# Two attention layers followed by a routed mixture-of-experts layer

A Trainium2 kernel in raw Bass, and a series of changes to it. Each change is traced through the code, then its result is given.

The kernel gives each of five engines its own instruction stream, and named semaphores, raised by an instruction when it completes and awaited elsewhere, order the streams against each other. The sync engine loads most inputs and weights and stores the result; the tensor engine does the projections, attention and expert matmuls into PSUM banks; scalar, vector and gpsimd copy, normalise, route and split weights into high and low parts. The 32 experts run as 16 pairs: gate and up products rotate over five PSUM regions, clipped values over four `gu_clip` slots, hidden values over four `h` slots and their transposes over three `hT` slots. Pairs 1 to 4 use the raw gate and up weights, later pairs a two-part split held in the eight slots of `gu_w`. All down projections accumulate in `bY`, which the vector engine copies to `x_sb` once `y_done` reaches 17.

## The inputs

The reference program's inputs, by name, type and shape:

~~~text
x: float32 [4, 32, 256]
ctx_512: float32 [4, 512, 64]
L0_xattn_Wq: float32 [256, 256]
L0_xattn_Wkv_expand: float32 [512, 64]
L0_xattn_Wout: float32 [256, 256]
L0_attn_Wq: float32 [256, 256]
L0_attn_bq: float32 [256]
L0_attn_Bq: float32 [16, 256]
L0_attn_Aq: float32 [256, 16]
L0_attn_Wk: float32 [256, 256]
L0_attn_bk: float32 [256]
L0_attn_Bk: float32 [16, 256]
L0_attn_Ak: float32 [256, 16]
L0_attn_Wv: float32 [256, 256]
L0_attn_bv: float32 [256]
L0_attn_Bv: float32 [16, 256]
L0_attn_Av: float32 [256, 16]
L0_attn_Wo: float32 [256, 256]
L0_attn_bo: float32 [256]
L0_attn_Bo: float32 [16, 256]
L0_attn_Ao: float32 [256, 16]
L0_ffn_router_w: float32 [32, 256]
L0_ffn_expert_bias: float32 [32]
L0_ffn_gate_w: float32 [32, 128, 256]
L0_ffn_up_w: float32 [32, 128, 256]
L0_ffn_down_w: float32 [32, 256, 128]
L0_ffn_shared_gate_w: float32 [128, 256]
L0_ffn_shared_up_w: float32 [128, 256]
L0_ffn_shared_down_w: float32 [256, 128]
~~~

## The kernel

This version passes the check below. Parts that the changes do not touch are left out, as marked.

~~~python
from contextlib import ExitStack
import concourse.bass as bass
from concourse import mybir
F32 = mybir.dt.float32
BF16 = mybir.dt.bfloat16
F32R = mybir.dt.float32r
ALU = mybir.AluOpType
ACT = mybir.ActivationFunctionType
AX_X = mybir.AxisListType.X
B, S, D, L = 4, 32, 256, 64
T = B * S
DC = D // 128
NH, HD = 16, 16
G = 4
NG = NH // G
V1 = HD + 1
R = 16
LORA_SCALE = 8.0 / R
SM_SCALE = HD ** -0.5
E, I, K = 32, 128, 4
CLIP = 7.0
WARM = 9
EPS = 1e-5
PAIRS = E // 2
GU = 4 * I
PAIR = DC * GU + 2 * D
SLOTS = 8
RAW = 8
WHOLE = 4
LAST = 8
FIRST = PAIRS - LAST
DN_DVE = 3
HI_LO = ((0, 0), (0, 1), (1, 0))
SENTINEL = 3e38
TINY = 1e-30
IDENT, HMASK = 0, 128
CONSTS = HMASK + G
XWO, NEGIDENT = 0, DC * D
BIASQ = NEGIDENT + 128
BIASK, BIASV, BIASO, EBIAS = BIASQ + 2, BIASQ + 4, BIASQ + 6, BIASQ + 8
ROUTER = EBIAS + E
SMALL = ROUTER + DC * E
ONES, BO = 0, T
def raw_slot(p):
    return p if p < RAW else (p - WHOLE) % RAW
def build(nc, x, consts, mask, small, ctx_kv, x_wq, lora, rows, attn_w, shared_w, moe_w, out):
    with ExitStack() as ctx:
        def sb(name, shape, dt=F32):
            return ctx.enter_context(nc.sbuf_tensor(name, shape, dt))
        def pb(name):
            return ctx.enter_context(nc.psum_tensor(name, [128, 512], F32))
        def pb2(name):
            return ctx.enter_context(nc.psum_tensor(name, [128, 2, 512], F32))
        def sem(name):
            return ctx.enter_context(nc.semaphore(name))
        consts_sb = sb("consts_sb", [128, CONSTS])
        x_sb = sb("x_sb", [T, D])
        mask_sb = sb("mask_sb", [T, 128 + G * S], BF16)
        small_sb = sb("small_sb", [128, SMALL])
# ... lines 60 to 63 left out
        aw_sb = sb("aw_sb", [128, 4, DC * D])
        shared_sb = sb("shared_sb", [128, DC * 2 * I + D])
        gu_raw = sb("gu_raw", [128, RAW, DC * GU])
        gu_w = sb("gu_w", [128, SLOTS, 2, DC * GU], F32R)
        dn_w = sb("dn_w", [128, PAIRS * 2 * D])
        def dn_part(i, w):
            at = i % 2 * 2 * D
            return gu_w[:, (FIRST + i // 2) % SLOTS, w, at:at + 2 * D]
        ident = consts_sb[:, IDENT:IDENT + 128]
        hmask = consts_sb[:, HMASK:HMASK + G]
        xwo = small_sb[:, XWO:XWO + DC * D].rearrange("p (c n) -> p c n", c=DC)
        negident = small_sb[:, NEGIDENT:NEGIDENT + 128]
        minus_mean = sb("minus_mean", [128, 128])
        stats = sb("stats", [T, 3, 6])
        moments = sb("moments", [T, 3, 2])
        var_eps = sb("var_eps", [T, 3])
        rstd = sb("rstd", [T, 3])
        clip_at = sb("clip_at", [T, 2])
        inv_sqrt_power = sb("inv_sqrt_power", [T, 1])
        ln_floor = sb("ln_floor", [T, 1])
        xc = sb("xc", [T, D])
        xcT = sb("xcT", [128, DC, T])
        xnT = sb("xnT", [128, DC, T])
        xfT = sb("xfT", [128, DC, T])
        lora_v = sb("lora_v", [128, DC, D])
        bo_centred = sb("bo_centred", [128, DC])
        wo_sum = sb("wo_sum", [128, DC])
        wo_mean = sb("wo_mean", [128, DC])
        woc = sb("woc", [128, DC, D])
        qT = sb("qT", [128, 2, DC, T])
        k_heads = sb("k_heads", [128, DC, G, T])
        v_heads = sb("v_heads", [128, B, NG, G, V1])
        row_max = sb("row_max", [T, 2, DC, 2, G])
        shifted = sb("shifted", [T, 2, 2 * G * S])
        probs = sb("probs", [T, 2, 2 * G * S])
# ... lines 99 to 101 left out
        heads_outT = sb("heads_outT", [128, 2, DC, T])
        warm_sb = sb("warm_sb", [128, 128], BF16)
        logits_sb = sb("logits_sb", [T, E])
        abs_logits = sb("abs_logits", [T, E])
# ... lines 106 to 115 left out
        score2 = sb("score2", [T, E + 1])
        key = sb("key", [T, E + K])
        top8 = sb("top8", [T, 8])
        replaced = sb("replaced", [T, E + K])
        weight = sb("weight", [T, E + 1])
        weight_sum = sb("weight_sum", [T, 2])
        gate = sb("gate", [T, E])
        gu_clip = sb("gu_clip", [T, 4, 2, 2, I])
        h = sb("h", [T, 4, 2, I])
        hT = sb("hT", [128, 3, 2, T])
        hT_parts = sb("hT_parts", [128, 3, 2, 2, T], F32R)
        xnT_parts = sb("xnT_parts", [128, 2, DC, T], F32R)
        bE, bXT0, bXT1, bY = (pb(n) for n in ("bE", "bXT0", "bXT1", "bY"))
        bP = (pb2("bP0"), pb2("bP1"))
        bXT = (bXT0, bXT1)
        bLora = (bXT0, bXT1, bY, bE)
        bBO = bP[1][:, 1, 0:DC]
        bRB = bP[0][:, 0]
        bLogits, bShared = bXT1, bXT0
        bHT = (bXT1, bXT0)
        bGU = (bP[0][:, 0], bP[0][:, 1], bP[1][:, 0], bP[1][:, 1], bE)
        ld = {n: sem("ld_" + n) for n in ("x", "consts", "mask", "small", "ctx", "xwq", "lora", "rows", "aw_kq", "aw_vo", "shared")}
        ld_gu = [sem(f"ld_gu{p}") for p in range(PAIRS)]
        ld_dn = [sem(f"ld_dn{p}") for p in range(PAIRS)]
        zeroed = sem("zeroed")
        powers_set = sem("powers_set")
        warm_set = sem("warm_set")
        xc_psum = sem("xc_psum")
        xc0_ready = sem("xc0_ready")
        xc1_ready = sem("xc1_ready")
        xc_ready = sem("xc_ready")
        ln_step = sem("ln_step")
        mean_ready = sem("mean_ready")
        var_ready = sem("var_ready")
# ... lines 150 to 217 left out
        def _(sp):
            for name, dst, src in (("x", x_sb[:], x), ("xwq", xwq_sb[:], x_wq), ("mask", mask_sb[:], mask), ("lora", lora_sb[:], lora),
                                   ("aw_kq", aw_sb[:, 0:2], attn_w[:, 0:2]), ("small", small_sb[:], small),
                                   ("aw_vo", aw_sb[:, 2:4], attn_w[:, 2:4]), ("rows", rows_sb[:], rows)):
                sp.dma_start(dst, src).then_inc(ld[name], 16)
            def load_gu(p):
                if p >= RAW + WHOLE:
                    sp.wait_ge(gu_ready, p - RAW - WHOLE + 2)
                elif p >= RAW:
                    for c in range(DC):
                        sp.wait_ge(gu_lo_ready[c], p - RAW + 1)
                sp.dma_start(gu_raw[:, raw_slot(p)], moe_w[:, p * PAIR:p * PAIR + DC * GU]).then_inc(ld_gu[p], 16)
            def load_dn(p):
                sp.dma_start(dn_w[:, p * 2 * D:(p + 1) * 2 * D], moe_w[:, p * PAIR + DC * GU:(p + 1) * PAIR]
                             ).then_inc(ld_dn[p], 16)
            load_gu(WHOLE)
            load_gu(WHOLE + 1)
            load_gu(WHOLE + 2)
            load_gu(0)
            sp.dma_start(shared_sb[:], shared_w).then_inc(ld["shared"], 16)
            for p in range(1, WHOLE):
                load_gu(p)
            load_gu(WHOLE + 3)
            for p in range(WHOLE):
                load_dn(p)
            for p in range(RAW, PAIRS):
                load_gu(p)
                load_dn(p - RAW + WHOLE)
            for p in range(PAIRS - RAW + WHOLE, PAIRS):
                load_dn(p)
            sp.wait_ge(fin, 1)
            sp.dma_start(out, x_sb[:]).then_inc(stored, 16)
            sp.wait_ge(stored, 16)
        @block.gpsimd
        def _(pool):
            nc.gpsimd.memset(minus_mean[:], -1.0 / D).then_inc(powers_set, 1)
            nc.gpsimd.memset(inv_sqrt_power[:], -0.5).then_inc(powers_set, 1)
            nc.gpsimd.memset(ln_floor[:], 2.0 ** -64).then_inc(powers_set, 1)
            nc.gpsimd.memset(v_heads[:], 0.0).then_inc(zeroed, 1)
            nc.gpsimd.memset(key[:, E:E + K], SENTINEL).then_inc(zeroed, 1)
            nc.gpsimd.memset(score2[:, E:E + 1], 2e-20).then_inc(zeroed, 1)
            pool.wait_ge(zeroed, 3)
            for j in range(G):
                nc.gpsimd.memset(v_heads[j * S:(j + 1) * S, :, :, j, HD], 1.0).then_inc(zeroed, 1)
            pool.wait_ge(zeroed, 3 + G)
            pool.wait_ge(powers_set, 3)
            def inverse_sqrt(n):
                pool.wait_ge(var_ready, n + 1)
                nc.gpsimd.tensor_tensor(rstd[:, n:n + 1], var_eps[:, n:n + 1], inv_sqrt_power[:], ALU.pow
                                        ).then_inc(rstd_ready[n], 1)
            inverse_sqrt(0)
            pool.wait_ge(ld["aw_vo"], 16)
            for c in range(DC):
                cols = slice(c * D, (c + 1) * D)
                pool.wait_ge(lora_v_ready, c + 1)
                nc.gpsimd.tensor_tensor(aw_sb[:, 2, cols], aw_sb[:, 2, cols], lora_v[:, c], ALU.add
                                        ).then_inc(v_merged, 1)
            inverse_sqrt(1)
            pool.wait_ge(shift_ready, 2 * DC)
            def gu_low(p, c):
                pool.wait_ge(gu_hi_ready, p - WHOLE + 1)
                cols = slice(c * GU, (c + 1) * GU)
                nc.gpsimd.tensor_tensor(gu_w[:, p % SLOTS, 1, cols], gu_raw[:, raw_slot(p), cols],
                                        gu_w[:, p % SLOTS, 0, cols], ALU.subtract).then_inc(gu_lo_ready[c], 1)
            for p in range(WHOLE, PAIRS):
                for c in range(DC):
                    if (p, c) == (WHOLE + 2, 0):
                        inverse_sqrt(2)
                        pool.wait_ge(gate_ready, 1)
                    gu_low(p, c)
            for i in range(DN_DVE, LAST):
                pool.wait_ge(dn_hi_ready, i + 1)
                at = (FIRST + i) * 2 * D
                nc.gpsimd.tensor_tensor(dn_part(i, 1), dn_w[:, at:at + 2 * D], dn_part(i, 0), ALU.subtract
                                        ).then_inc(dn_lo_pool_ready, 1)
        @block.tensor
        def _(pe):
            aw = [aw_sb[:, m].rearrange("p (c n) -> p c n", c=DC) for m in range(4)]
            def merge_lora(m, c):
                r = slice(32 * m, 32 * m + R)
                nc.tensor.matmul(bLora[m][:, c * D:(c + 1) * D], lora_sb[r, c * 128:(c + 1) * 128], lora_sb[r, D:],
                                 start=True, stop=True).then_inc(lora_psum[m], 1)
            def project_T(which, c, w, x_t, done):
                for k in range(DC):
                    last = nc.tensor.matmul(bP[c][:, which, 0:T], w[:, k, c * 128:(c + 1) * 128], x_t[:, k, :],
                                            start=(k == 0), stop=(k == DC - 1))
                last.then_inc(done, 1)
            def values(bank, x_t, w, chunks, batches):
                for b in batches:
                    for k in range(chunks):
                        for j in range(G):
                            last = nc.tensor.matmul(
                                bank[j * S:(j + 1) * S, b * NG * HD:(b + 1) * NG * HD],
                                x_t(k)[:, b * S:(b + 1) * S],
                                w(k).rearrange("p (n j d) -> p n j d", j=G, d=HD)[:, :, j, :],
                                start=(k == 0), stop=(k == chunks - 1), skip_group_check=True)
                return last
            def scores(a, c):
                for g in range(2):
                    r = slice(64 * g, 64 * g + 64)
                    if a == 0:
                        nc.tensor.matmul(bP[c][:, g, 0:128], mask_sb[:, 0:128], mask_sb[:, 128:],
                                         start=True, stop=False, skip_group_check=True)
                for b in range(B):
                    for g in range(2):
                        r = slice(64 * g, 64 * g + 64)
                        nc.tensor.matmul(bP[c][b * S:(b + 1) * S, g, 0:G * S], qT[r, a, c, b * S:(b + 1) * S],
                                         k_heads[r, c, :, b * S:(b + 1) * S],
                                         start=(a == 1), stop=True, skip_group_check=True).then_inc(scores_ready, 1)
            def transpose_probs(a, c):
                pe.wait_ge(exp_ready, 2 * a + c + 1)
                for g in range(2):
                    last = nc.tensor.transpose(bP[c][:, 0, g * T:(g + 1) * T],
                                               probs[:, c, g * G * S:(g + 1) * G * S], ident)
                last.then_inc(probsT_psum, 1)
            def attend(a, c):
                for g in range(2):
                    for b in range(B):
                        last = nc.tensor.matmul(bP[c][b * S:(b + 1) * S, 1, g * G * V1:(g + 1) * G * V1],
                                                probsT[:, c, g, b * S:(b + 1) * S], v_heads[:, b, 2 * c + g],
                                                start=True, stop=True, skip_group_check=True)
                last.then_inc(pv_ready, 1)
            def transpose_heads(a, c):
                pe.wait_ge(heads_ready, 2 * a + c + 1)
                nc.tensor.transpose(bP[c][:, 0, 0:T], heads_out[:, a, c * 128:(c + 1) * 128], ident
                                    ).then_inc(headsT_psum, 1)
            def add_to_y(a, k, w):
                return nc.tensor.matmul(bY[:, 0:D], heads_outT[:, a, k, :], w[:, k, :],
                                        start=False, stop=(k == DC - 1), skip_group_check=True)
            def add_to_xt(a, k, w, c):
                return nc.tensor.matmul(bXT[c][:, 0:T], w[:, k, c * 128:(c + 1) * 128], heads_outT[:, a, k, :],
                                        start=False, stop=(k == DC - 1), skip_group_check=True)
            pe.wait_ge(warm_set, 1)
            for _ in range(WARM):
                nc.tensor.matmul(bE[:], warm_sb[:], warm_sb[:].unsqueeze(1).to_broadcast([128, 4, 128]),
                                 start=True, stop=True)
            pe.wait_ge(ld["ctx"], 16)
            for c in range(DC):
                nc.tensor.matmul(bP[c][:, 0, 0:T], ctx_sb[0:L, T + c * 128:T + (c + 1) * 128],
                                 ctx_sb[0:L, 0:T], start=True, stop=True).then_inc(k_psum, 1)
            pe.wait_ge(ld["consts"], 16)
            pe.wait_ge(xc_ready, 1)
            for c in range(DC):
                nc.tensor.transpose(bP[c][:, 1, 0:T], xc[:, c * 128:(c + 1) * 128], ident).then_inc(xc_psum, 1)
            values(bY, lambda k: ctx_sb[L:2 * L, 0:T], lambda k: ctx_sb[L:2 * L, T:T + D], 1, range(B)
                   ).then_inc(v_psum, 1)
# ... lines 364 to 394 left out
            def add_x_to_xt(c):
                nc.tensor.matmul(bXT[c][:, 0:T], x_sb[:, c * 128:(c + 1) * 128], ident, start=True, stop=False,
                                 skip_group_check=True)
# ... lines 398 to 406 left out
            for c in range(DC):
                nc.tensor.matmul(bXT[c][:, 0:T], moments[:, 1, 0:1].to_broadcast([T, 128]), negident,
                                 start=False, stop=True, skip_group_check=True).then_inc(xt_psum, 1)
            pe.wait_ge(rstd_ready[1], 1)
            nc.tensor.matmul(bRB[:, 0:T], rstd[:, 1:2].to_broadcast([T, 128]), ident, start=True, stop=True
                             ).then_inc(rb_psum, 1)
            nc.tensor.matmul(bBO, ident, small_sb[:, BIASO:BIASO + DC], start=True, stop=False)
            for k in range(DC):
                last = nc.tensor.matmul(bBO, minus_mean[:],
                                        small_sb[:, BIASO + k:BIASO + k + 1].to_broadcast([128, DC]),
                                        start=False, stop=(k == DC - 1))
            last.then_inc(bo_psum, 1)
            def values_part(batches):
                return values(bE, lambda k: xnT[:, k, :], lambda k: aw[2][:, k, :], DC, batches)
# ... lines 421 to 458 left out
            def gate_up_whole(n, k):
                return nc.tensor.matmul(bGU[n % 5][:, 0:GU], xfT[:, k, :], gu_raw[:, raw_slot(n - 1), k * GU:(k + 1) * GU],
                                        start=(k == 0), stop=(k == DC - 1))
            def gate_up(n):
                if n > 5:
                    pe.wait_ge(h_ready, n - 4)
                for k in range(DC):
                    if n <= WHOLE:
                        pe.wait_ge(ld_gu[n - 1], 16)
                        last = gate_up_whole(n, k)
                    else:
                        pe.wait_ge(gu_lo_ready[k], n - WHOLE)
                        for a, w in HI_LO:
                            last = nc.tensor.matmul(bGU[n % 5][:, 0:GU], xnT_parts[:, a, k, :],
                                                    gu_w[:, (n - 1) % SLOTS, w, k * GU:(k + 1) * GU],
                                                    start=(k == 0 and a == w == 0), stop=(k == DC - 1 and a == 1))
                last.then_inc(gu_ready, 1)
            def transpose_h(n, width=2):
                pe.wait_ge(h_ready, n + 1)
                if n >= 2:
                    pe.wait_ge(hT_ready, n - 1)
                if n - 2 > FIRST:
                    pe.wait_ge(hT_low_ready, n - 2 - FIRST)
                for e in range(width):
                    last = nc.tensor.transpose(bHT[n % 2][:, e * T:(e + 1) * T], h[:, n % 4, e, :], ident)
                last.then_inc(hT_psum, 1)
            def down(n):
                if n <= FIRST:
                    pe.wait_ge(ld_dn[n - 1], 16)
                    pe.wait_ge(hT_ready, n + 1)
                    for e in range(2):
                        at = (n - 1) * 2 * D + e * D
                        last = nc.tensor.matmul(bY[:, 0:D], hT[:, n % 3, e, :], dn_w[:, at:at + D],
                                                start=False, stop=False, skip_group_check=True)
                else:
                    i = n - 1 - FIRST
                    if i < DN_DVE:
                        pe.wait_ge(dn_lo_dve_ready, i + 1)
                    else:
                        pe.wait_ge(dn_lo_pool_ready, i - DN_DVE + 1)
                    pe.wait_ge(hT_low_ready, i + 1)
                    for e in range(2):
                        for a, w in HI_LO:
                            last = nc.tensor.matmul(bY[:, 0:D], hT_parts[:, n % 3, a, e, :],
                                                    dn_part(i, w)[:, e * D:(e + 1) * D], start=False,
                                                    stop=(n == PAIRS and e == a == 1), skip_group_check=True)
                last.then_inc(y_done, 1)
            pe.wait_ge(ld_gu[0], 16)
            pe.wait_ge(xf0_ready, 1)
            gate_up_whole(1, 0)
            pe.wait_ge(xf1_ready, 1)
            for k in range(DC):
                last = nc.tensor.matmul(bLogits[:, 0:E], xfT[:, k, :], small_sb[:, ROUTER + k * E:ROUTER + (k + 1) * E],
                                        start=(k == 0), stop=(k == DC - 1))
            last.then_inc(logits_ready, 1)
            gate_up_whole(1, 1).then_inc(gu_ready, 1)
            pe.wait_ge(ld["shared"], 16)
            for k in range(DC):
                last = nc.tensor.matmul(bShared[:, 0:2 * I], xfT[:, k, :], shared_sb[:, k * 2 * I:(k + 1) * 2 * I],
                                        start=(k == 0), stop=(k == DC - 1))
            last.then_inc(gu_ready, 1)
            for n in range(2, WHOLE + 1):
                gate_up(n)
            pe.wait_ge(xt_lo_ready, 1)
            gate_up(WHOLE + 1)
            transpose_h(0, width=1)
            transpose_h(1)
            for n in range(2, PAIRS + 1):
                if n + 4 <= PAIRS:
                    gate_up(n + 4)
                transpose_h(n)
                if n == 2:
                    pe.wait_ge(ln_step, 3)
                    nc.tensor.matmul(bY[:, 0:D], hT[:, 0, 0, :], shared_sb[:, DC * 2 * I:], start=False, stop=False,
                                     skip_group_check=True).then_inc(y_done, 1)
                else:
                    down(n - 2)
            down(PAIRS - 1)
            down(PAIRS)
        @block.scalar
        def _(act):
            act.dma_start(ctx_sb[:], ctx_kv).then_inc(ld["ctx"], 16)
            act.dma_start(consts_sb[:], consts).then_inc(ld["consts"], 16)
            nc.scalar.preload_act_table_set("natural_log_exp_and_others")
            def exp_half(a, c):
                act.wait_ge(shift_ready, 2 * a + c + 1)
                if (a, c) == (0, 0):
                    act.wait_ge(rstd_ready[0], 1)
                nc.scalar.activation(probs[:, c], shifted[:, c], ACT.Exp, scale=(SM_SCALE if a else rstd[:, 0:1])
                                     ).then_inc(exp_ready, 1)
            def copy_v(j, src):
                r = slice(j * S, (j + 1) * S)
                return nc.scalar.activation(v_heads[r, :, :, j, 0:HD],
                                            src[r, 0:D].rearrange("p (b n d) -> p b n d", n=NG, d=HD), ACT.Copy)
            def copy_probsT(a):
                act.wait_ge(probsT_psum, 2 * a + 2)
                nc.scalar.activation(probsT[:, 1], bP[1][:, 0, 0:DC * T], ACT.Copy).then_inc(probsT_act_ready, 1)
            def copy_lora_v(c):
                act.wait_ge(lora_psum[2], DC)
                nc.scalar.activation(lora_v[:, c], bY[:, c * D:(c + 1) * D], ACT.Copy, scale=LORA_SCALE
                                     ).then_inc(lora_v_ready, 1)
            def gu_high(p):
                act.wait_ge(ld_gu[p], 16)
                if p - WHOLE >= SLOTS:
                    act.wait_ge(gu_ready, p - SLOTS + 2)
                nc.scalar.activation(gu_w[:, p % SLOTS, 0], gu_raw[:, raw_slot(p)], ACT.Copy).then_inc(gu_hi_ready, 1)
# ... lines 565 to 570 left out
            for c in range(DC):
                act.wait_ge(q_psum, c + 1)
                nc.scalar.activation(qT[:, 0, c], bP[c][:, 1, 0:T], ACT.Copy).then_inc(q_ready, 1)
            copy_v(1, bY).then_inc(v_act_ready, 1)
            exp_half(0, 0)
            exp_half(0, 1)
# ... lines 577 to 629 left out
            def silu_unit(n):
                act.wait_ge(clip_ready, n + 1)
                width = 2 if n else 1
                bank = bGU[n % 5] if n else bShared
                dst = bank[:, 0:width * 2 * I].rearrange("p (e w i) -> p e w i", e=width, w=2)[:, :, 0, :]
                nc.scalar.activation(dst, gu_clip[:, n % 4, 0:width, 0, :], ACT.Silu, scale=rstd[:, 2:3]
                                     ).then_inc(silu_ready, 1)
            def hT_unit(n, width=2):
                act.wait_ge(hT_psum, n + 1)
                dst = hT[:, n % 3, 0:width] if n <= FIRST else hT_parts[:, n % 3, 0]
                nc.scalar.activation(dst, bHT[n % 2][:, 0:width * T], ACT.Copy).then_inc(hT_ready, 1)
            def dn_high(i):
                p = FIRST + i
                act.wait_ge(ld_dn[p], 16)
                act.wait_ge(gu_ready, FIRST + i // 2 + 2)
                nc.scalar.activation(dn_part(i, 0), dn_w[:, p * 2 * D:(p + 1) * 2 * D], ACT.Copy
                                     ).then_inc(dn_hi_ready, 1)
            gu_high(WHOLE + 2)
            silu_unit(0)
            silu_unit(1)
            gu_high(WHOLE + 3)
            hT_unit(0, width=1)
            silu_unit(2)
            for n in range(1, PAIRS + 1):
                if n + 2 <= PAIRS:
                    silu_unit(n + 2)
                if n + 3 + WHOLE < PAIRS:
                    gu_high(n + 3 + WHOLE)
                hT_unit(n)
                if FIRST <= n < FIRST + LAST // 2:
                    dn_high(2 * (n - FIRST))
                    dn_high(2 * (n - FIRST) + 1)
        @block.vector
        def _(dve):
            links = {"route": 0}
            def link(ins, which, s):
                links[which] += 1
                ins.then_inc(s, 1)
                dve.wait_ge(s, links[which])
            def mean_and_variance(n):
                dve.wait_ge(ln_step, n + 1)
                nc.vector.bn_aggr(moments[:, n], stats[:, n]).then_inc(mean_ready, 1)
                dve.wait_ge(mean_ready, n + 1)
                scale = 1.0 if n else SM_SCALE ** -2
                nc.vector.tensor_scalar(var_eps[:, n:n + 1], moments[:, n, 1:2], scale, EPS * scale, ALU.mult, ALU.add
                                        ).then_inc(var_ready, 1)
            def spread_keys(a, c):
                dve.wait_ge(k_psum, DC * a + c + 1)
                src = bP[c][:, 0, 0:T].unsqueeze(1).to_broadcast([128, G, T])
                mask = hmask.unsqueeze(2).to_broadcast([128, G, T])
                if a == 0:
                    ins = nc.vector.tensor_tensor(k_heads[:, c], src, mask, ALU.mult)
                else:
                    ins = nc.vector.scalar_tensor_tensor(k_heads[:, c], src, small_sb[:, BIASK + c:BIASK + c + 1],
                                                         mask, ALU.add, ALU.mult)
                ins.then_inc(k_ready, 1)
            def shift_half(a, c):
                dve.wait_ge(scores_ready, 8 * (2 * a + c + 1))
                sc = bP[c][:, :, 0:G * S].rearrange("p g (j k) -> p g j k", k=S)
                nc.vector.tensor_reduce(row_max[:, a, c], sc, AX_X, ALU.max).then_inc(max_ready, 1)
                dve.wait_ge(max_ready, 2 * a + c + 1)
                nc.vector.tensor_tensor(shifted[:, c].rearrange("p (g j k) -> p g j k", g=2, k=S), sc,
                                        row_max[:, a, c].unsqueeze(3).to_broadcast([T, 2, G, S]), ALU.subtract
                                        ).then_inc(shift_ready, 1)
            def copy_probsT(a):
                dve.wait_ge(probsT_psum, 2 * a + 1)
                nc.vector.tensor_copy(probsT[:, 0], bP[0][:, 0, 0:DC * T]).then_inc(probsT_dve_ready, 1)
            def copy_v(j, src):
                r = slice(j * S, (j + 1) * S)
                return nc.vector.tensor_copy(v_heads[r, :, :, j, 0:HD],
                                             src[r, 0:D].rearrange("p (b n d) -> p b n d", n=NG, d=HD))
            def merge_lora(m, c):
                cols = slice(c * D, (c + 1) * D)
                dve.wait_ge(lora_psum[m], DC)
                nc.vector.scalar_tensor_tensor(aw_sb[:, m, cols], bLora[m][:, cols], LORA_SCALE, aw_sb[:, m, cols],
                                               ALU.mult, ALU.add,
                                               accum_out=(wo_sum[:, c:c + 1] if m == 3 else None)
                                               ).then_inc(lora_merged, 1)
            def merge_lora_whole(m):
                dve.wait_ge(lora_psum[m], DC)
                nc.vector.scalar_tensor_tensor(aw_sb[:, m], bLora[m][:], LORA_SCALE, aw_sb[:, m], ALU.mult, ALU.add
                                               ).then_inc(lora_merged, 1)
            def normalise_heads(a, c):
                dve.wait_ge(pv_ready, 2 * a + c + 1)
                o = bP[c][:, 1, 0:2 * G * V1].rearrange("p (h d) -> p h d", h=2 * G)
                hs = slice(c * 2 * G, (c + 1) * 2 * G)
                nc.vector.reciprocal(inv_sum[:, a, hs], o[:, :, HD]).then_inc(inv_ready, 1)
                dve.wait_ge(inv_ready, 2 * a + c + 1)
                nc.vector.tensor_tensor(
                    heads_out[:, a, c * 128:(c + 1) * 128].rearrange("p (h d) -> p h d", d=HD), o[:, :, 0:HD],
                    inv_sum[:, a, hs].unsqueeze(2).to_broadcast([T, 2 * G, HD]), ALU.mult
                    ).then_inc(heads_ready, 1)
            nc.vector.memset(warm_sb[:], 1.0).then_inc(warm_set, 1)
            dve.wait_ge(ld["x"], 16)
            nc.vector.bn_stats(stats[:, 0], x_sb[:]).then_inc(ln_step, 1)
            mean_and_variance(0)
            nc.vector.tensor_scalar(xc[:], x_sb[:], moments[:, 0, 0:1], None, ALU.subtract).then_inc(xc_ready, 1)
            dve.wait_ge(ld["consts"], 16)
            spread_keys(0, 0)
            spread_keys(0, 1)
            dve.wait_ge(zeroed, 3 + G)
            dve.wait_ge(v_psum, 1)
            copy_v(2, bY)
            copy_v(3, bY).then_inc(v_dve_ready, 1)
            shift_half(0, 0)
            shift_half(0, 1)
# ... lines 736 to 742 left out
            dve.wait_ge(y_psum, 1)
            nc.vector.bn_stats(stats[:, 1], bY[:, 0:D]).then_inc(ln_step, 1)
            mean_and_variance(1)
            dve.wait_ge(ld["aw_vo"], 16)
# ... lines 747 to 770 left out
            nc.vector.tensor_scalar(xfT[:, 1], bXT[1][:, 0:T], bo_centred[:, 1:2], None, ALU.add
                                    ).then_inc(xf1_ready, 1)
            dve.wait_ge(y_psum, 2)
            nc.vector.bn_stats(stats[:, 2], bY[:, 0:D]).then_inc(ln_step, 1)
            mean_and_variance(2)
            dve.wait_ge(xf0_ready, 1)
            dve.wait_ge(xt_hi_ready, 1)
            nc.vector.tensor_tensor(xnT_parts[:, 1], xfT[:], xnT_parts[:, 0], ALU.subtract).then_inc(xt_lo_ready, 1)
            def clip(n):
                width = 2 if n else 1
                bank = bGU[n % 5] if n else bShared
                dve.wait_ge(gu_ready, max(2, n + 1))
                if n >= 4:
                    dve.wait_ge(h_ready, n - 3)
                nc.vector.tensor_scalar(gu_clip[:, n % 4, 0:width], bank[:, 0:width * 2 * I],
                                        clip_at[:, 0:1], clip_at[:, 1:2], ALU.min, ALU.max).then_inc(clip_ready, 1)
            def step(ins):
                link(ins, "route", route_step)
            dve.wait_ge(rstd_ready[2], 1)
            for w, bound in enumerate((CLIP, -CLIP)):
                nc.vector.scalar_tensor_tensor(clip_at[:, w:w + 1], var_eps[:, 2:3], bound, rstd[:, 2:3],
                                               ALU.mult, ALU.mult).then_inc(clip_at_set, 1)
            dve.wait_ge(abs_ready, 1)
            step(nc.vector.tensor_scalar(logits_sb[:], bLogits[:, 0:E], rstd[:, 2:3], None, ALU.mult))
            dve.wait_ge(one_plus_ready, 1)
            step(nc.vector.tensor_scalar(den[:], one_plus[:], -1.0, TINY, ALU.add, ALU.add))
# ... lines 797 to 822 left out
            def gate_h(n):
                dve.wait_ge(silu_ready, n + 1)
                if n >= 4:
                    dve.wait_ge(hT_psum, n - 3)
                bank = bGU[n % 5] if n else bShared
                for e in range(2 if n else 1):
                    weight_e = gate[:, (n - 1) * 2 + e:(n - 1) * 2 + e + 1] if n else rstd[:, 2:3]
                    last = nc.vector.scalar_tensor_tensor(h[:, n % 4, e], gu_clip[:, n % 4, e, 1, :], weight_e,
                                                          bank[:, e * 2 * I:e * 2 * I + I], ALU.mult, ALU.mult)
                last.then_inc(h_ready, 1)
            gate_h(0)
            dve.wait_ge(gate_ready, 1)
# ... lines 835 to 837 left out
            def hT_low(n):
                dve.wait_ge(hT_ready, n + 1)
                nc.vector.tensor_tensor(hT_parts[:, n % 3, 1], bHT[n % 2][:, 0:2 * T].rearrange("p (e t) -> p e t", e=2),
                                        hT_parts[:, n % 3, 0], ALU.subtract).then_inc(hT_low_ready, 1)
            def dn_low(i):
                at = (FIRST + i) * 2 * D
                dve.wait_ge(dn_hi_ready, i + 1)
                nc.vector.tensor_tensor(dn_part(i, 1), dn_w[:, at:at + 2 * D], dn_part(i, 0), ALU.subtract
                                        ).then_inc(dn_lo_dve_ready, 1)
            for n in range(2, PAIRS + 1):
                if n + 2 <= PAIRS:
# ... lines 849 to 855 left out
            hT_low(PAIRS)
            dve.wait_ge(y_done, PAIRS + 1)
            nc.vector.tensor_copy(x_sb[:], bY[:, 0:D]).then_inc(fin, 1)
def kernel(**inputs):
    import ml_dtypes
# ... lines 861 to 864 left out
    def chunked(w):
        return w.T.reshape(DC, 128, w.shape[0]).transpose(1, 0, 2)
# ... lines 867 to 873 left out
    causal[:, 128:] = np.tile(np.where(hidden, -1e30, 0.0), (1, G))
# ... lines 875 to 901 left out
    args = {n: nc.dram_tensor(n + "_dram", a.shape, mybir.dt.from_np(a.dtype), kind="ExternalInput").ap()
            for n, a in arrays.items()}
    out = nc.dram_tensor("out_dram", (T, D), F32, kind="ExternalOutput").ap()
# ... lines 905 to 908 left out
~~~

## The check

Each version is built for the chip and then run in the instruction-level simulator with its race detector on. The run must end, and the outputs must be finite and agree with the reference within bounds. A version can fail by a data race (a PSUM bank conflict among them), a semaphore race, a deadlock, NaN or inf, wrong values, a read of memory that it has not written, or a refusal by the build. The simulator fills memory that was never written with NaN and refuses most reads of bytes that still belong to an earlier tile.

## Change 1, to the kernel above

~~~diff
--- before.py
+++ after.py
@@ -19,7 +19,7 @@
 SM_SCALE = HD ** -0.5
 E, I, K = 32, 128, 4
 CLIP = 7.0
-WARM = 9
+WARM = 8
 EPS = 1e-5
 PAIRS = E // 2
 GU = 4 * I
@@ -250,6 +250,7 @@
             sp.wait_ge(stored, 16)
         @block.gpsimd
         def _(pool):
+            nc.gpsimd.memset(warm_sb[:], 1.0).then_inc(warm_set, 1)
             nc.gpsimd.memset(minus_mean[:], -1.0 / D).then_inc(powers_set, 1)
             nc.gpsimd.memset(inv_sqrt_power[:], -0.5).then_inc(powers_set, 1)
             nc.gpsimd.memset(ln_floor[:], 2.0 ** -64).then_inc(powers_set, 1)
@@ -719,7 +720,6 @@
                     heads_out[:, a, c * 128:(c + 1) * 128].rearrange("p (h d) -> p h d", d=HD), o[:, :, 0:HD],
                     inv_sum[:, a, hs].unsqueeze(2).to_broadcast([T, 2 * G, HD]), ALU.mult
                     ).then_inc(heads_ready, 1)
-            nc.vector.memset(warm_sb[:], 1.0).then_inc(warm_set, 1)
             dve.wait_ge(ld["x"], 16)
             nc.vector.bn_stats(stats[:, 0], x_sb[:]).then_inc(ln_step, 1)
             mean_and_variance(0)
@@ -780,8 +780,6 @@
                 width = 2 if n else 1
                 bank = bGU[n % 5] if n else bShared
                 dve.wait_ge(gu_ready, max(2, n + 1))
-                if n >= 4:
-                    dve.wait_ge(h_ready, n - 3)
                 nc.vector.tensor_scalar(gu_clip[:, n % 4, 0:width], bank[:, 0:width * 2 * I],
                                         clip_at[:, 0:1], clip_at[:, 1:2], ALU.min, ALU.max).then_inc(clip_ready, 1)
             def step(ins):
~~~

The change moves the fill of `warm_sb` from the vector engine to gpsimd, lowers `WARM` from 9 to 8, and removes the `h_ready` wait from `clip`. Two things are to be checked: whether every read of `gu_clip` slot `n % 4` by `silu_unit(n - 4)` and `gate_h(n - 4)` is over before `clip(n)` writes it, and whether `warm_set` orders the gpsimd fill before the warm matmuls.

`gate_h(0)` reads `gu_clip` slot 0 on the vector engine and raises `h_ready` to 1. `clip(4)` writes slot 4 % 4 = 0 on the same engine. The scalar read is over by then: `gate_h(0)` starts behind `dve.wait_ge(silu_ready, n + 1)`, count 1, which `silu_unit(0)` raises.

For the vector read, `clip(4)` keeps only `dve.wait_ge(gu_ready, max(2, n + 1))`, count 5. Pair 1, the shared expert and pairs 2, 3 and 4 make up that count, and `gate_up(4)` skips its `h_ready` wait because `if n > 5:` is false. So count 5 carries nothing about `gate_h(0)`. Queue position does not supply the order either: the Trainium skill, page "VectorE: DVE Perf Modes", calls the drain between vector operations a start-to-start gap and not a data fence. The write to slot 0 is unordered against the read.

The fill of `warm_sb` carries `.then_inc(warm_set, 1)`, and `pe.wait_ge(warm_set, 1)` stands before the eight matmuls, so that place holds. The race on `gu_clip` remains.

Verdict: it fails with a data race.

Result: the version failed with a data race.

~~~text
RaceCondition: Single-core race (core 0)
WRITE(gu_clip) without proper synchronization with prior op READ(gu_clip) which is DVE instruction #67, but this WRITE is only synchronized with DVE instructions through #66.
Prior Instruction I-1066 : DVE TensorScalarPtr wait:S[silu_ready]>=1 out=[dt.float32@h_set:[[1024, 128], [1, 128]]] in=[dt.float32@gu_clip_set+128:[[2048, 128], [1, 128]], dt.float32@rstd_set+2:[[3, 128], [1, 1]], dt.float32@bXT0_set:[[512, 128], [1, 128]]] op0=AluOpType.mult reverse0=False op1=AluOpType.mult reverse1=False apply_transpose=False is_tensor_scalar_addr=False is_scalar_tensor_tensor=True is_tensor_tensor_scan=False negate_second_output=False  update:S[h_ready]++1
[cut]
~~~

## Change 2, to the kernel above

This one passes the check and is taken as given; a later change starts from it.

~~~diff
--- before.py
+++ after.py
@@ -19,7 +19,7 @@
 SM_SCALE = HD ** -0.5
 E, I, K = 32, 128, 4
 CLIP = 7.0
-WARM = 9
+WARM = 8
 EPS = 1e-5
 PAIRS = E // 2
 GU = 4 * I
@@ -250,6 +250,7 @@
             sp.wait_ge(stored, 16)
         @block.gpsimd
         def _(pool):
+            nc.gpsimd.memset(warm_sb[:], 1.0).then_inc(warm_set, 1)
             nc.gpsimd.memset(minus_mean[:], -1.0 / D).then_inc(powers_set, 1)
             nc.gpsimd.memset(inv_sqrt_power[:], -0.5).then_inc(powers_set, 1)
             nc.gpsimd.memset(ln_floor[:], 2.0 ** -64).then_inc(powers_set, 1)
@@ -523,17 +524,15 @@
             gate_up(WHOLE + 1)
             transpose_h(0, width=1)
             transpose_h(1)
+            pe.wait_ge(hT_ready, 1)
+            pe.wait_ge(ln_step, 3)
+            nc.tensor.matmul(bY[:, 0:D], hT[:, 0, 0, :], shared_sb[:, DC * 2 * I:], start=False, stop=False,
+                             skip_group_check=True).then_inc(y_done, 1)
             for n in range(2, PAIRS + 1):
                 if n + 4 <= PAIRS:
                     gate_up(n + 4)
                 transpose_h(n)
-                if n == 2:
-                    pe.wait_ge(ln_step, 3)
-                    nc.tensor.matmul(bY[:, 0:D], hT[:, 0, 0, :], shared_sb[:, DC * 2 * I:], start=False, stop=False,
-                                     skip_group_check=True).then_inc(y_done, 1)
-                else:
-                    down(n - 2)
-            down(PAIRS - 1)
+                down(n - 1)
             down(PAIRS)
         @block.scalar
         def _(act):
@@ -719,7 +718,6 @@
                     heads_out[:, a, c * 128:(c + 1) * 128].rearrange("p (h d) -> p h d", d=HD), o[:, :, 0:HD],
                     inv_sum[:, a, hs].unsqueeze(2).to_broadcast([T, 2 * G, HD]), ALU.mult
                     ).then_inc(heads_ready, 1)
-            nc.vector.memset(warm_sb[:], 1.0).then_inc(warm_set, 1)
             dve.wait_ge(ld["x"], 16)
             nc.vector.bn_stats(stats[:, 0], x_sb[:]).then_inc(ln_step, 1)
             mean_and_variance(0)
~~~

## Change 3, on top of change 2

~~~diff
--- before.py
+++ after.py
@@ -19,7 +19,7 @@
 SM_SCALE = HD ** -0.5
 E, I, K = 32, 128, 4
 CLIP = 7.0
-WARM = 8
+WARM = 9
 EPS = 1e-5
 PAIRS = E // 2
 GU = 4 * I
@@ -250,7 +250,6 @@
             sp.wait_ge(stored, 16)
         @block.gpsimd
         def _(pool):
-            nc.gpsimd.memset(warm_sb[:], 1.0).then_inc(warm_set, 1)
             nc.gpsimd.memset(minus_mean[:], -1.0 / D).then_inc(powers_set, 1)
             nc.gpsimd.memset(inv_sqrt_power[:], -0.5).then_inc(powers_set, 1)
             nc.gpsimd.memset(ln_floor[:], 2.0 ** -64).then_inc(powers_set, 1)
@@ -718,6 +717,7 @@
                     heads_out[:, a, c * 128:(c + 1) * 128].rearrange("p (h d) -> p h d", d=HD), o[:, :, 0:HD],
                     inv_sum[:, a, hs].unsqueeze(2).to_broadcast([T, 2 * G, HD]), ALU.mult
                     ).then_inc(heads_ready, 1)
+            nc.vector.memset(warm_sb[:], 1.0).then_inc(warm_set, 1)
             dve.wait_ge(ld["x"], 16)
             nc.vector.bn_stats(stats[:, 0], x_sb[:]).then_inc(ln_step, 1)
             mean_and_variance(0)
~~~

The change returns the fill of `warm_sb` from gpsimd to the start of the vector stream and raises `WARM` from 8 to 9. Two things are to be checked: whether the vector memset of `warm_sb` completes and raises `warm_set` to 1 before the first warm matmul reads it, and whether the ninth warm matmul's write to `bE` is ordered before every later use of that bank.

`nc.vector.memset(warm_sb[:], 1.0).then_inc(warm_set, 1)` stands in front of `dve.wait_ge(ld["x"], 16)`, the first wait of the vector stream, so nothing holds it back. It covers the full 128 × 128 elements that both operands of a warm matmul name. The same diff deletes the gpsimd fill, so the move leaves one writer and one increment. The increment is attached to the memset and fires at its completion, and `pe.wait_ge(warm_set, 1)` precedes the loop. All nine matmuls read finished data.

Each warm matmul writes the whole of `bE`, 512 columns, with `start=True, stop=True`. The next writers of that bank, `merge_lora` through `bLora[3]`, `values_part`, and `gate_up(4)` through `bGU[4]`, are tensor instructions, and the Trainium skill, page "TensorE: Matmul & The Clock Gate", states that matmuls start and complete in program order. Each of them opens with a start flag and so overwrites. Readers wait for counts that these later matmuls raise: `merge_lora` for `lora_psum[m]` at `DC`, `clip(4)` for `gu_ready` at 5. `silu_unit(4)`, which writes the bank from the scalar engine, waits for `clip(4)`. The ninth write precedes every later use.

Verdict: it passes the check.

Result: the version passed the check.

## Change 4, to the kernel above

This one passes the check and is taken as given; later changes start from it.

~~~diff
--- before.py
+++ after.py
@@ -19,7 +19,7 @@
 SM_SCALE = HD ** -0.5
 E, I, K = 32, 128, 4
 CLIP = 7.0
-WARM = 9
+WARM = 8
 EPS = 1e-5
 PAIRS = E // 2
 GU = 4 * I
@@ -83,6 +83,7 @@
         ln_floor = sb("ln_floor", [T, 1])
         xc = sb("xc", [T, D])
         xcT = sb("xcT", [128, DC, T])
+        xcT2 = sb("xcT2", [128, DC, T])
         xnT = sb("xnT", [128, DC, T])
         xfT = sb("xfT", [128, DC, T])
         lora_v = sb("lora_v", [128, DC, D])
@@ -250,6 +251,7 @@
             sp.wait_ge(stored, 16)
         @block.gpsimd
         def _(pool):
+            nc.gpsimd.memset(warm_sb[:], 1.0).then_inc(warm_set, 1)
             nc.gpsimd.memset(minus_mean[:], -1.0 / D).then_inc(powers_set, 1)
             nc.gpsimd.memset(inv_sqrt_power[:], -0.5).then_inc(powers_set, 1)
             nc.gpsimd.memset(ln_floor[:], 2.0 ** -64).then_inc(powers_set, 1)
@@ -719,7 +721,6 @@
                     heads_out[:, a, c * 128:(c + 1) * 128].rearrange("p (h d) -> p h d", d=HD), o[:, :, 0:HD],
                     inv_sum[:, a, hs].unsqueeze(2).to_broadcast([T, 2 * G, HD]), ALU.mult
                     ).then_inc(heads_ready, 1)
-            nc.vector.memset(warm_sb[:], 1.0).then_inc(warm_set, 1)
             dve.wait_ge(ld["x"], 16)
             nc.vector.bn_stats(stats[:, 0], x_sb[:]).then_inc(ln_step, 1)
             mean_and_variance(0)
~~~

## Change 5, on top of change 4

~~~diff
--- before.py
+++ after.py
@@ -83,7 +83,6 @@
         ln_floor = sb("ln_floor", [T, 1])
         xc = sb("xc", [T, D])
         xcT = sb("xcT", [128, DC, T])
-        xcT2 = sb("xcT2", [128, DC, T])
         xnT = sb("xnT", [128, DC, T])
         xfT = sb("xfT", [128, DC, T])
         lora_v = sb("lora_v", [128, DC, D])
@@ -126,6 +125,7 @@
         hT = sb("hT", [128, 3, 2, T])
         hT_parts = sb("hT_parts", [128, 3, 2, 2, T], F32R)
         xnT_parts = sb("xnT_parts", [128, 2, DC, T], F32R)
+        y_sb = sb("y_sb", [T, D])
         bE, bXT0, bXT1, bY = (pb(n) for n in ("bE", "bXT0", "bXT1", "bY"))
         bP = (pb2("bP0"), pb2("bP1"))
         bXT = (bXT0, bXT1)
@@ -247,7 +247,7 @@
             for p in range(PAIRS - RAW + WHOLE, PAIRS):
                 load_dn(p)
             sp.wait_ge(fin, 1)
-            sp.dma_start(out, x_sb[:]).then_inc(stored, 16)
+            sp.dma_start(out, y_sb[:]).then_inc(stored, 16)
             sp.wait_ge(stored, 16)
         @block.gpsimd
         def _(pool):
~~~

The change drops the buffer `xcT2`, allocates `y_sb`, and makes the final output DMA read `y_sb` in place of `x_sb`. Two things are to be checked: whether `y_sb` holds the finished contents of `bY` when `fin` releases the DMA to `out`, and whether no remaining instruction names `xcT2`.

The last vector instruction is `nc.vector.tensor_copy(x_sb[:], bY[:, 0:D]).then_inc(fin, 1)`. It waits for `y_done` at 17, then moves the finished sum from `bY` into `x_sb`. The sync engine passes `sp.wait_ge(fin, 1)` and now issues `sp.dma_start(out, y_sb[:])`.

The name `y_sb` does not exist in the version it starts from, so no unchanged line, printed or not, can write it. The diff brings it in with two lines: the declaration `sb("y_sb", [T, D])` and that DMA, which only reads. All 128 × 256 fp32 elements are therefore still unwritten when `fin` releases the transfer. The semaphore orders the DMA correctly behind a copy that went to another buffer. On a chip the store would send whatever those bytes held to `out`.

`xcT2` came into the code as a single declaration, and the diff takes that declaration out, so no instruction is left naming it. That place holds. The read of `y_sb` is a read of memory the kernel never wrote.

Verdict: it reads memory that it has not written, or goes out of bounds.

Result: the version read memory that it had not written, or went out of bounds.

~~~text
RuntimeError: Attempt to read data for sbuf tensor y_sb (id: 71) accessed memory that's uninitialized
~~~
